# Rework of the last quarter-batch tail: residual added on TensorE, statistics and normalisation read straight from PSUM, work shared among VectorE, ScalarE and GpSimd

A Trainium2 kernel in raw Bass, reviewed for correctness before it was run.

## The reference

~~~python
import numpy as np
import jax
import jax.numpy as jnp
def _softmax(x, axis=-1):
    return jax.nn.softmax(x, axis=axis)
def _gelu(x):
    return jax.nn.gelu(x, approximate=True)
def _silu(x):
    return jax.nn.silu(x)
def _sigmoid(x):
    return jax.nn.sigmoid(x)
def _layernorm(x, axis=-1, eps=1e-05):
    m = jnp.mean(x, axis=axis, keepdims=True)
    v = jnp.var(x, axis=axis, keepdims=True)
    return (x - m) / jnp.sqrt(v + eps)
def _scatter_add(tgt, idx, src, axis=0):
    return tgt.at[idx].add(src)
def _segment_sum(src, seg, n):
    return jax.ops.segment_sum(src, seg, n)
kernel_name = 'mk_adj_resnorm_d1_adj_r2_f619af'
def setup_inputs(seed: int=0):
    np.random.seed(seed)
    _w = jnp.asarray
    def _rec_inputs():
        import jax
        import jax.numpy as jnp
        _gk = jax.random.key(seed)
        x = -0.0002928 + 1 * jax.random.normal(jax.random.fold_in(_gk, 1), (8, 1024, 128), jnp.float32)
        _w = (1.0 + jnp.arange(1024, dtype=jnp.float32)) ** (-0.5)
        _w = _w / _w.mean()
        _pij = jnp.clip(0.015625 * _w[:, None] * _w[None, :], 0.0, 1.0)
        _a = jax.random.uniform(jax.random.fold_in(_gk, 2), (8, 1024, 1024)) < _pij
        adj = _a.astype(jnp.int32)
        return (x, adj)
    x, adj = _rec_inputs()
    def _L0_gnn_setup():
        import jax, jax.numpy as jnp
        import numpy as np
        B, N, D_IN, D_OUT, R = (8, 1024, 128, 128, 4)
        key = jax.random.key(seed)
        k1, k2, k3, k4 = jax.random.split(key, 4)
        x = jax.random.normal(k1, (B, N, D_IN), dtype=jnp.float32)
        adj = jnp.zeros((1,), dtype=jnp.float32)
        relation = jax.random.randint(k2, (B, N, N), 0, R + 1, dtype=jnp.int32)
        weight = jax.random.normal(k3, (R, D_IN, D_OUT), dtype=jnp.float32) * 0.05
        bias = jax.random.normal(k4, (D_OUT,), dtype=jnp.float32) * 0.05
        return {'x': x, 'adj': adj, 'relation': relation, 'weight': weight, 'bias': bias}
    _L0_gnn_all = _L0_gnn_setup()
    _L0_gnn_in = {k: v for k, v in _L0_gnn_all.items() if k in ('adj', 'weight', 'bias')}
    del _L0_gnn_all
    return {'x': x, 'adj': adj, 'L0_gnn_adj': _L0_gnn_in['adj'], 'L0_gnn_weight': _L0_gnn_in['weight'], 'L0_gnn_bias': _L0_gnn_in['bias']}
def reference(x, adj, L0_gnn_adj, L0_gnn_weight, L0_gnn_bias):
    import jax
    import jax.numpy as jnp
    def _L0_gnn_ref(x, adj, relation, weight, bias):
        import jax, jax.numpy as jnp
        import numpy as np
        B, N, D_IN, D_OUT, R = (8, 1024, 128, 128, 4)
        rel_ids = jnp.arange(1, weight.shape[0] + 1, dtype=relation.dtype)
        masks = (relation[None] == rel_ids[:, None, None, None]).astype(x.dtype)
        h = jnp.einsum('rbnm,bmd->rbnd', masks, x)
        y = jnp.einsum('rbnd,rdo->bno', h, weight)
        return y + bias
    x = _layernorm(x + _L0_gnn_ref(x, L0_gnn_adj, adj, L0_gnn_weight, L0_gnn_bias), axis=-1)
    return x
_drawn_inputs = setup_inputs
def setup_inputs(seed=0):
    import zlib
    import numpy as np
    out = dict(_drawn_inputs(seed))
    spreads = {}
    factors = {}
    for name, (base, spread) in spreads.items():
        noise = np.random.default_rng([zlib.crc32(name.encode()), seed]).standard_normal(out[name].shape)
        drawn = base * np.exp(spread * noise) if base else spread * noise
        out[name] = jnp.asarray(drawn.astype(out[name].dtype))
    for name, factor in factors.items():
        out[name] = (out[name] * factor).astype(out[name].dtype)
    return out
~~~

## The kernel before

This version passed the check below.

~~~python
import concourse.bass as bass
from concourse import mybir
from contextlib import ExitStack
WORD = 4
CH = 4
SET = 60.0
CAP = 2.0
FULL = 2048.5
def relational_layer(nc, x, adj, weight, bias, out):
    fp32, fp32r, bf16 = mybir.dt.float32, mybir.dt.float32r, mybir.dt.bfloat16
    code = mybir.dt.float8e5
    i32, u32, u8 = mybir.dt.int32, mybir.dt.uint32, mybir.dt.uint8
    ALU, ACT, AX = mybir.AluOpType, mybir.ActivationFunctionType, mybir.AxisListType
    B, N, D = x.shape
    R = weight.shape[0]
    P = 128
    TILES = N // P
    J = N // (WORD * P)
    O = TILES // CH
    OP = O * P
    HT = 2 * O
    UNITS = CH * B
    HALVES = 2 * B
    NADJ = 8
    NX = 4
    NMASK = 4
    NMT = 4
    NTOTAL = 3
    NBANK = 3
    NTP = 3
    NY = 2
    BANK = 512
    EPS = 1e-5
    LAST = B - 1
    PARTS = (0, 32, 64)
    x_p = x.rearrange("b (p t) d -> b p (t d)", p=P)
    out_p = out.rearrange("b (p t) d -> b p (t d)", p=P)
    adj_p = adj.rearrange("b (p c o) m -> b c p (o m)", p=P, c=CH)
    ctx = ExitStack()
    with ctx:
        def sb(name, shape, dt):
            return ctx.enter_context(nc.sbuf_tensor(name, shape, dt))
        def pb(name, shape, dt):
            return ctx.enter_context(nc.psum_tensor(name, shape, dt))
        def sem(name):
            return ctx.enter_context(nc.semaphore(name))
        adj_sb = sb("adj_sb", [P, NADJ, O * N], i32)
        mask = sb("mask", [P, NMASK, O * N], u8)
        maskT = sb("maskT", [P, NMT, J, WORD, OP], fp32r)
        counts = sb("counts", [P, UNITS], fp32)
        x_sb = sb("x_sb", [P, NX, TILES, D], fp32)
        x_hi = sb("x_hi", [P, 2, TILES, D], fp32r)
        x_lo = sb("x_lo", [P, 2, TILES, D], fp32r)
        h_sb = sb("h_sb", [P, 2, HT, P], fp32)
        w_sb = sb("w_sb", [P, R, D], fp32)
        bias_rows = sb("bias_rows", [P, D], fp32)
        bias_rest = sb("bias_rest", [P, D], fp32)
        bias_fine = sb("bias_fine", [P, D], fp32)
        bias_parts = sb("bias_parts", [P, D], bf16)
        spread = sb("spread", [P, P], bf16)
        identity = sb("identity", [P, P], fp32)
        ones = sb("ones", [P, P], fp32)
        power = sb("power", [P, TILES], fp32)
        total = sb("total", [P, NTOTAL, TILES, D], fp32)
        stats = sb("stats", [P, 2, TILES, 6], fp32)
        mean_var = sb("mean_var", [P, 2, TILES, 2], fp32)
        var_eps = sb("var_eps", [P, 2, TILES], fp32)
        minus_mean = sb("minus_mean", [P, 2, TILES], fp32)
        scale = sb("scale", [P, 2, TILES], fp32)
        shift = sb("shift", [P, 2, TILES], fp32)
        out_sb = sb("out_sb", [P, B, TILES, D], fp32)
        above = sb("above", [P, 2], fp32)
        warm = sb("warm", [P, BANK], bf16)
        scratch = sb("scratch", [P, R * CH + 2], fp32)
        act_scratch = sb("act_scratch", [P, R * CH + 1], fp32)
        flag = sb("flag", [1, 1], i32)
        h_all = adj_sb[:, CH:CH + 2].rearrange("d n w -> d (n w)").bitcast(fp32).rearrange(
            "d (r t p) -> d r t p", r=R, t=TILES)
        h_ps = pb("h_ps", [P, NBANK, BANK], fp32)
        y_ps = pb("y_ps", [P, NY, HT, D], fp32)
        tp_ps = pb("tp_ps", [P, NTP, BANK], fp32)
        weights_loaded = sem("weights_loaded")
        bias_cleared = sem("bias_cleared")
        bias_loaded = sem("bias_loaded")
        bias_split = sem("bias_split")
        const_set = sem("const_set")
        warm_set = sem("warm_set")
        scratch_set = sem("scratch_set")
        x_loaded = [sem(f"x_loaded{s}") for s in range(NX)]
        adj_loaded = [sem(f"adj_loaded{s}") for s in range(NADJ)]
        masked = sem("masked")
        turned = sem("turned")
        expanded = sem("expanded")
        hi_made = sem("hi_made")
        lo_made = sem("lo_made")
        multiplied = sem("multiplied")
        h_copied = sem("h_copied")
        projected = sem("projected")
        added = sem("added")
        measured = sem("measured")
        aggregated = sem("aggregated")
        var_ready = sem("var_ready")
        negated = sem("negated")
        scaled = sem("scaled")
        shifted = sem("shifted")
        normed = sem("normed")
        act_normed = sem("act_normed")
        stored = sem("stored")
        flag_step = sem("flag_step")
        flag_counted = sem("flag_counted")
        flag_ready = sem("flag_ready")
        g_loaded = sem("g_loaded")
        g_hi_made = sem("g_hi_made")
        g_split = sem("g_split")
        g_masked = sem("g_masked")
        g_turned = sem("g_turned")
        g_expanded = sem("g_expanded")
        g_multiplied = sem("g_multiplied")
        g_h_copied = sem("g_h_copied")
        g_projected = sem("g_projected")
        g_added = sem("g_added")
        g_measured = sem("g_measured")
        g_aggregated = sem("g_aggregated")
        g_var_ready = sem("g_var_ready")
        g_scaled = sem("g_scaled")
        g_normed = sem("g_normed")
        g_stored = sem("g_stored")
        ALL = slice(0, TILES)
        HALF = [slice(0, HT), slice(HT, TILES)]
        QUARTER = [slice(c * O, (c + 1) * O) for c in range(CH)]
        def flat(tiles):
            return tiles.rearrange("p t d -> p (t d)")
        def upper(values):
            return values.bitcast(bf16).rearrange("p (d two) -> p two d", two=2)[:, 1, :]
        def load_adj(eng, b, ch, slot, done):
            eng.dma_start(adj_sb[:, slot], adj_p[b, ch]).then_inc(done, 16)
        def load_x(eng, b, slot, done):
            eng.dma_start(flat(x_sb[:, slot]), x_p[b]).then_inc(done, 16)
        def store(eng, b, place, tiles, done):
            eng.dma_start(out_p[b][:, tiles.start * D:tiles.stop * D], flat(out_sb[:, place, tiles])).then_inc(done, 16)
        def take_lo(eng, x_slot, slot, tiles, done, by):
            eng.tensor_tensor(flat(x_lo[:, slot, tiles]), flat(x_sb[:, x_slot, tiles]),
                              flat(x_hi[:, slot, tiles]).bitcast(fp32), ALU.subtract).then_inc(done, by)
        def turn_words(of, bank, done):
            words = of.bitcast(fp32).rearrange("p (o k j) -> p o j k", o=O, j=J)
            for j in range(J):
                for o in range(O):
                    place = (j * O + o) * P
                    last = nc.tensor.transpose(tp_ps[:, bank, place:place + P], words[:, o, j], identity[:, :])
            last.then_inc(done, 1)
        def turned_codes(bank):
            return tp_ps[:, bank].bitcast(code).rearrange("k (j q e) -> k j e q", j=J, e=WORD)
        def part_products(part, slot, places, bank, first, last_part):
            n = (places.stop - places.start) * OP
            for t in range(TILES):
                last = nc.tensor.matmul(h_ps[:, bank, 0:n], (x_hi, x_lo)[part][:, slot, t, :],
                                        maskT[:, places, t // WORD, t % WORD, :],
                                        start=(first and t == 0), stop=(last_part and t == TILES - 1))
            return last
        def spread_bias(y, tiles, first):
            n = tiles.stop - tiles.start
            return nc.tensor.matmul(y[:, 0:n, :], spread[:, :], bias_parts[:, :].unsqueeze(1).to_broadcast([P, n, D]),
                                    start=first, stop=not first, skip_group_check=True)
        def project(h_of, y, relations, tiles, first):
            for n, s in enumerate(range(tiles.start, tiles.stop)):
                for r in range(relations):
                    last = nc.tensor.matmul(y[:, n, :], h_of(r)[:, s], w_sb[:, r, :], start=(first and r == 0 and n == 0),
                                            stop=(not first and r == relations - 1 and s == tiles.stop - 1),
                                            skip_group_check=True)
            return last
        def measure_rows(slot, place, tiles, done, by):
            for s in range(tiles.start, tiles.stop):
                last = nc.vector.bn_stats(stats[:, slot, s, :], total[:, place, s, :])
            last.then_inc(done, by)
        def aggregate_rows(slot, tiles, done, by):
            for s in range(tiles.start, tiles.stop):
                last = nc.vector.bn_aggr(mean_var[:, slot, s, :], stats[:, slot, s, :])
            last.then_inc(done, by)
        def lift_variance(eng, slot, tiles, done, by):
            eng.tensor_scalar(var_eps[:, slot, tiles], mean_var[:, slot, tiles, 1], EPS, None, ALU.add).then_inc(done, by)
        def row_scales(slot, tiles, done, by):
            nc.gpsimd.tensor_tensor(scale[:, slot, tiles], var_eps[:, slot, tiles], power[:, tiles], ALU.pow).then_inc(done, by)
        def normalize(b, slot, place, tiles, done, by):
            for s in tiles:
                last = nc.vector.tensor_scalar(out_sb[:, b, s, :], total[:, place, s, :], mean_var[:, slot, s, 0:1],
                                               scale[:, slot, s:s + 1], ALU.subtract, ALU.mult)
            last.then_inc(done, by)
        block = ctx.enter_context(nc.Block())
        @block.sync
        def _(sp):
            def load_unit(u):
                if u >= NADJ:
                    sp.wait_ge(masked, u - NADJ + 1)
                load_adj(sp, u // CH, u % CH, u % NADJ, adj_loaded[u % NADJ])
            def load_batch(b):
                if b >= NX:
                    sp.wait_ge(added, CH * (b - NX + 1))
                load_x(sp, b, b % NX, x_loaded[b % NX])
            load_unit(0)
            load_batch(0)
            for u in range(1, UNITS):
                load_unit(u)
                if u % CH == (2 if u >= CH else 3) and u // CH + 1 < B:
                    load_batch(u // CH + 1)
            for b in range(LAST):
                sp.wait_ge(normed, CH * (b + 1))
                sp.wait_ge(act_normed, CH * (b + 1))
                store(sp, b, b, ALL, stored)
            sp.wait_ge(normed, CH * LAST + 2)
            sp.wait_ge(act_normed, CH * LAST + 2)
            store(sp, LAST, LAST, HALF[0], stored)
            for c in range(2):
                sp.wait_ge(normed, CH * LAST + 3 + c)
                sp.wait_ge(act_normed, CH * LAST + 3)
                store(sp, LAST, LAST, QUARTER[2 + c], stored)
            sp.wait_ge(flag_ready, 1)
            again = sp.value_load(flag[0:1, 0:1], min_val=0, max_val=P)
            sp.wait_ge(stored, 16 * (LAST + 3))
            with sp.If(again > 0):
                sp.dma_start(w_sb[:, 1:R, :], weight[1:R].rearrange("r d o -> d r o")).then_inc(weights_loaded, 16)
                sp.sem_inc(g_stored, 16)
                with sp.Fori(0, B) as b:
                    sp.wait_ge(g_stored, 16 * (b + 1))
                    load_x(sp, b, 0, g_loaded)
                    for ch in range(CH):
                        load_adj(sp, b, ch, ch, g_loaded)
                    sp.wait_ge(g_normed, b + 1)
                    store(sp, b, 0, ALL, g_stored)
                sp.wait_ge(g_stored, 16 * (B + 1))
            sp.end_ifs()
        @block.gpsimd
        def _(pool):
            nc.gpsimd.memset(warm[:, :], 0.0).then_inc(warm_set, 1)
            nc.gpsimd.memset(bias_rows[:, :], 0.0).then_inc(bias_cleared, 1)
            nc.gpsimd.memset(ones[:, :], 1.0).then_inc(const_set, 1)
            pool.wait_ge(const_set, 1)
            nc.gpsimd.affine_select(identity[:, :], ones[:, :], [[-1, P]], ALU.is_equal, 0.0, base=0,
                                    channel_multiplier=1).then_inc(const_set, 1)
            nc.gpsimd.memset(power[:, :], -0.5).then_inc(const_set, 1)
            nc.gpsimd.memset(spread[:, :], 1.0).then_inc(const_set, 1)
            nc.gpsimd.memset(bias_parts[:, :], 0.0).then_inc(bias_split, 1)
            def split_bias():
                pool.wait_ge(bias_loaded, 16 * len(PARTS))
                nc.gpsimd.tensor_tensor(bias_rest[:, :], bias_rows[:, :], upper(bias_rows[:, :]),
                                        ALU.subtract).then_inc(bias_split, 1)
                pool.wait_ge(bias_split, 2)
                nc.gpsimd.tensor_tensor(bias_fine[:, :], bias_rest[:, :], upper(bias_rest[:, :]),
                                        ALU.subtract).then_inc(bias_split, 1)
            def hi(b):
                pool.wait_ge(x_loaded[b % NX], 16 * (b // NX + 1))
                if b == 1:
                    pool.wait_ge(lo_made, 2)
                else:
                    pool.wait_ge(multiplied, CH * (b - 1))
                nc.gpsimd.tensor_copy(flat(x_hi[:, b % 2]), flat(x_sb[:, b % NX])).then_inc(hi_made, 1)
            def lo_half(b, half):
                pool.wait_ge(hi_made, b + 1)
                pool.wait_ge(masked, CH * b + 2 * half + 1)
                take_lo(nc.gpsimd, b % NX, b % 2, HALF[half], lo_made, 1)
            def scales(b, tiles, count, by):
                pool.wait_ge(aggregated, count)
                if b >= 2:
                    pool.wait_ge(normed, CH * (b - 1))
                    pool.wait_ge(act_normed, CH * (b - 1))
                lift_variance(nc.gpsimd, b % 2, tiles, var_ready, by)
                nc.gpsimd.tensor_scalar(minus_mean[:, b % 2, tiles], mean_var[:, b % 2, tiles, 0], -1.0, 0.0,
                                        ALU.mult, ALU.add).then_inc(negated, by)
                pool.wait_ge(var_ready, count)
                row_scales(b % 2, tiles, scaled, by)
                pool.wait_ge(scaled, count)
                pool.wait_ge(negated, count)
                nc.gpsimd.tensor_tensor(shift[:, b % 2, tiles], minus_mean[:, b % 2, tiles], scale[:, b % 2, tiles],
                                        ALU.mult).then_inc(shifted, by)
            def scales_half(hf):
                scales(hf // 2, HALF[hf % 2], 2 * (hf + 1), 2)
            split_bias()
            hi(1)
            scales_half(0)
            for b in range(1, B):
                if b + 1 < B:
                    hi(b + 1)
                    lo_half(b + 1, 0)
                scales_half(2 * b - 1)
                if b + 1 < B:
                    lo_half(b + 1, 1)
                scales_half(2 * b)
            scales(LAST, QUARTER[2], 2 * (HALVES - 1) + 1, 1)
            pool.wait_ge(aggregated, 2 * HALVES)
            lift_variance(nc.gpsimd, LAST % 2, QUARTER[3], var_ready, 1)
            pool.wait_ge(var_ready, 2 * HALVES)
            row_scales(LAST % 2, QUARTER[3], scaled, 1)
            pool.wait_ge(flag_ready, 1)
            again = pool.value_load(flag[0:1, 0:1], min_val=0, max_val=P)
            with pool.If(again > 0):
                with pool.Fori(0, B) as b:
                    pool.wait_ge(g_hi_made, b + 1)
                    take_lo(nc.gpsimd, 0, 0, ALL, g_split, 1)
                    pool.wait_ge(g_var_ready, b + 1)
                    row_scales(0, ALL, g_scaled, 1)
            pool.end_ifs()
        @block.scalar
        def _(act):
            def expand(u):
                act.wait_ge(turned, u + 1)
                if u >= NMT:
                    act.wait_ge(multiplied, u - NMT + 1)
                nc.scalar.activation(maskT[:, u % NMT], turned_codes(u % NTP), ACT.Copy,
                                     accum_out=counts[:, u:u + 1]).then_inc(expanded, 1)
            def copy_half(hf):
                act.wait_ge(multiplied, 2 * (hf + 1))
                if hf >= 2:
                    act.wait_ge(projected, 2 * (hf - 1))
                nc.scalar.activation(h_sb[:, hf % 2].rearrange("d t p -> d (t p)"), h_ps[:, hf % NBANK],
                                     ACT.Copy).then_inc(h_copied, 2)
            def copy_quarter(hf, c):
                act.wait_ge(multiplied, 2 * hf + c + 1)
                if hf >= 2:
                    act.wait_ge(projected, 2 * (hf - 1))
                nc.scalar.activation(h_sb[:, hf % 2, QUARTER[c]].rearrange("d t p -> d (t p)"),
                                     h_ps[:, (hf + c) % NBANK, 0:OP], ACT.Copy).then_inc(h_copied, 1)
            def finish(b, tiles, count, by):
                act.wait_ge(shifted, count)
                for s in tiles:
                    last = nc.scalar.activation(out_sb[:, b, s, :], total[:, b % NTOTAL, s, :], ACT.Identity,
                                                bias=shift[:, b % 2, s:s + 1], scale=scale[:, b % 2, s:s + 1])
                last.then_inc(act_normed, by)
            def finish_half(hf):
                finish(hf // 2, range(HT * (hf % 2) + 1, HT * (hf % 2) + HT, O), 2 * (hf + 1), 2)
            act.wait_ge(bias_cleared, 1)
            for q in PARTS:
                act.dma_start(bias_rows[q:q + 1, :], bias.unsqueeze(0)).then_inc(bias_loaded, 16)
            act.dma_start(w_sb[:, 0, :], weight[0]).then_inc(weights_loaded, 16)
            expand(0)
            expand(1)
            copy_quarter(0, 0)
            expand(2)
            copy_quarter(0, 1)
            expand(3)
            expand(4)
            expand(5)
            for hf in range(2, HALVES - 1):
                copy_half(hf - 1)
                expand(2 * hf + 2)
                if hf >= 3:
                    finish_half(hf - 3)
                expand(2 * hf + 3)
            copy_half(HALVES - 2)
            finish_half(HALVES - 4)
            copy_quarter(HALVES - 1, 0)
            finish_half(HALVES - 3)
            copy_quarter(HALVES - 1, 1)
            finish_half(HALVES - 2)
            finish(LAST, (HT + 1,), 2 * (HALVES - 1) + 1, 1)
            act.wait_ge(scratch_set, 1)
            act.wait_ge(flag_ready, 1)
            again = act.value_load(flag[0:1, 0:1], min_val=0, max_val=P)
            with act.If(again > 0):
                with act.Fori(0, B) as b:
                    for r in range(R):
                        for half in range(2):
                            for ch in (2 * half, 2 * half + 1):
                                k = CH * R * b + CH * r + ch
                                act.wait_ge(g_turned, k + 1)
                                if r > 0:
                                    act.wait_ge(g_multiplied, 2 * R * b + 2 * r + half - 1)
                                nc.scalar.copy(act_scratch[:, CH * r + ch + 1:CH * r + ch + 2], act_scratch[:, 0:1])
                                nc.scalar.activation(maskT[:, ch], turned_codes(ch % NTP), ACT.Copy).then_inc(g_expanded, 1)
                            act.wait_ge(g_multiplied, 2 * R * b + 2 * r + half + 1)
                            nc.scalar.copy(h_all[:, r, HALF[half]].rearrange("d t p -> d (t p)"),
                                           h_ps[:, half]).then_inc(g_h_copied, 1)
            act.end_ifs()
        @block.vector
        def _(dve):
            nc.vector.memset(act_scratch[:, :], 0.0).then_inc(scratch_set, 1)
            def convert(u):
                dve.wait_ge(adj_loaded[u % NADJ], 16 * (u // NADJ + 1))
                if u >= NMASK:
                    dve.wait_ge(turned, u - NMASK + 1)
                nc.vector.tensor_scalar(mask[:, u % NMASK], adj_sb[:, u % NADJ].bitcast(u32), CAP, SET,
                                        ALU.min, ALU.mult).then_inc(masked, 1)
            def add(b, y, tiles, count, by):
                dve.wait_ge(projected, count)
                if b >= NTOTAL:
                    dve.wait_ge(act_normed, CH * (b - NTOTAL + 1))
                nc.vector.tensor_tensor(total[:, b % NTOTAL, tiles], y, x_sb[:, b % NX, tiles], ALU.add).then_inc(added, by)
            def measure(b, tiles, count, by):
                dve.wait_ge(added, count)
                measure_rows(b % 2, b % NTOTAL, tiles, measured, by)
            def variances(b, tiles, count, by):
                dve.wait_ge(measured, count)
                aggregate_rows(b % 2, tiles, aggregated, by)
            def finish(b, tiles, count, by):
                dve.wait_ge(scaled, count)
                normalize(b, b % 2, b % NTOTAL, tiles, normed, by)
            def add_half(hf):
                add(hf // 2, y_ps[:, hf % NY], HALF[hf % 2], 2 * (hf + 1), 2)
            def measure_half(hf):
                if hf >= 4:
                    dve.wait_ge(shifted, 2 * (hf - 3))
                measure(hf // 2, HALF[hf % 2], 2 * (hf + 1), 2)
                variances(hf // 2, HALF[hf % 2], 2 * (hf + 1), 2)
            def finish_half(hf):
                finish(hf // 2, range(HT * (hf % 2), HT * (hf % 2) + HT, O), 2 * (hf + 1), 2)
            def add_quarter(c):
                add(LAST, y_ps[:, (1 + c) % NY, 0:O], QUARTER[2 + c], 2 * (HALVES - 1) + c + 1, 1)
            def measure_quarter(c):
                count = 2 * (HALVES - 1) + c + 1
                measure(LAST, QUARTER[2 + c], count, 1)
                variances(LAST, QUARTER[2 + c], count, 1)
            def finish_quarter(c, tiles):
                finish(LAST, tiles, 2 * (HALVES - 1) + c + 1, 1)
            def find_others():
                dve.wait_ge(expanded, UNITS)
                nc.vector.reduce_max(above[:, 0:1], counts[:, :], AX.X).then_inc(flag_step, 1)
                dve.wait_ge(flag_step, 1)
                nc.vector.tensor_scalar(above[:, 1:2], above[:, 0:1], FULL, None, ALU.is_gt).then_inc(flag_step, 1)
            def place_bias():
                dve.wait_ge(bias_split, 3)
                for q, part in zip(PARTS, (bias_rows, bias_rest, bias_fine)):
                    last = nc.vector.tensor_copy(bias_parts[q:q + 1, :], upper(part[q:q + 1, :]))
                last.then_inc(bias_split, 1)
            convert(0)
            dve.wait_ge(x_loaded[0], 16)
            nc.vector.tensor_copy(flat(x_hi[:, 0]), flat(x_sb[:, 0])).then_inc(hi_made, 1)
            dve.wait_ge(hi_made, 1)
            take_lo(nc.vector, 0, 0, ALL, lo_made, 2)
            convert(1)
            convert(2)
            place_bias()
            convert(3)
            dve.wait_ge(hi_made, 2)
            take_lo(nc.vector, 1, 1, ALL, lo_made, 2)
            convert(4)
            for hf in range(1, HALVES - 1):
                for u in (2 * hf + 3, 2 * hf + 4):
                    if u < UNITS:
                        convert(u)
                add_half(hf - 1)
                measure_half(hf - 1)
                if hf >= 2:
                    finish_half(hf - 2)
            find_others()
            add_half(HALVES - 2)
            measure_half(HALVES - 2)
            finish_half(HALVES - 3)
            dve.wait_ge(flag_counted, 1)
            nc.vector.tensor_copy(flag[:, :], tp_ps[0:1, 0, 0:1]).then_inc(flag_ready, 1)
            add_quarter(0)
            measure_quarter(0)
            finish_half(HALVES - 2)
            add_quarter(1)
            measure_quarter(1)
            finish_quarter(0, (HT,))
            finish_quarter(1, (HT + O, HT + O + 1))
            dve.wait_ge(flag_ready, 1)
            again = dve.value_load(flag[0:1, 0:1], min_val=0, max_val=P)
            with dve.If(again > 0):
                with dve.Fori(0, B) as b:
                    dve.wait_ge(g_loaded, 16 * (1 + CH) * (b + 1))
                    nc.vector.memset(scratch[:, 0:1], 0.0)
                    nc.vector.tensor_copy(flat(x_hi[:, 0]), flat(x_sb[:, 0])).then_inc(g_hi_made, 1)
                    for r in range(R):
                        for ch in range(CH):
                            if r > 0:
                                dve.wait_ge(g_turned, CH * R * b + CH * r + ch - CH + 1)
                                nc.vector.memset(scratch[:, CH * r + ch:CH * r + ch + 1], 0.0)
                            nc.vector.tensor_scalar(mask[:, ch], adj_sb[:, ch], float(r + 1), SET, ALU.is_equal,
                                                    ALU.mult).then_inc(g_masked, 1)
                    dve.wait_ge(g_projected, 2 * (b + 1))
                    for half in range(2):
                        last = nc.vector.tensor_tensor(total[:, 0, HALF[half]], y_ps[:, half], x_sb[:, 0, HALF[half]], ALU.add)
                    last.then_inc(g_added, 1)
                    dve.wait_ge(g_added, b + 1)
                    measure_rows(0, 0, ALL, g_measured, 1)
                    dve.wait_ge(g_measured, b + 1)
                    nc.vector.memset(scratch[:, R * CH:R * CH + 1], 0.0)
                    aggregate_rows(0, ALL, g_aggregated, 1)
                    dve.wait_ge(g_aggregated, b + 1)
                    lift_variance(nc.vector, 0, ALL, g_var_ready, 1)
                    dve.wait_ge(g_scaled, b + 1)
                    normalize(0, 0, 0, range(TILES), g_normed, 1)
            dve.end_ifs()
        @block.tensor
        def _(pe):
            def turn(u):
                pe.wait_ge(masked, u + 1)
                if u >= NTP:
                    pe.wait_ge(expanded, u - NTP + 1)
                turn_words(mask[:, u % NMASK], u % NTP, turned)
            def project_half(hf):
                if hf >= NY:
                    pe.wait_ge(added, 2 * (hf - NY + 1))
                pe.wait_ge(h_copied, 2 * (hf + 1))
                project(lambda r: h_sb[:, hf % 2], y_ps[:, hf % NY], 1, HALF[0], True)
                spread_bias(y_ps[:, hf % NY], HALF[0], False).then_inc(projected, 2)
            def project_quarter(hf, c):
                pe.wait_ge(added, 2 * (hf - 1 + c))
                spread_bias(y_ps[:, (1 + c) % NY], QUARTER[0], True)
                pe.wait_ge(h_copied, 2 * hf + c + 1)
                project(lambda r: h_sb[:, hf % 2], y_ps[:, (1 + c) % NY], 1, QUARTER[c], False).then_inc(projected, 1)
            def hi_products(hf):
                b = hf // 2
                place = 2 * hf % NMT
                pe.wait_ge(expanded, 2 * hf + 2)
                pe.wait_ge(hi_made, b + 1)
                if hf >= NBANK:
                    pe.wait_ge(h_copied, 2 * (hf - NBANK + 1))
                part_products(0, b % 2, slice(place, place + 2), hf % NBANK, True, False)
            def lo_products(hf):
                b = hf // 2
                place = 2 * hf % NMT
                pe.wait_ge(lo_made, 2 * (b + 1))
                part_products(1, b % 2, slice(place, place + 2), hf % NBANK, False, True).then_inc(multiplied, 2)
            def hi_quarter(hf, c):
                place = (2 * hf + c) % NMT
                pe.wait_ge(expanded, 2 * hf + c + 1)
                pe.wait_ge(hi_made, hf // 2 + 1)
                part_products(0, hf // 2 % 2, slice(place, place + 1), (hf + c) % NBANK, True, False)
            def lo_quarter(hf, c):
                place = (2 * hf + c) % NMT
                pe.wait_ge(lo_made, 2 * (hf // 2 + 1))
                part_products(1, hf // 2 % 2, slice(place, place + 1), (hf + c) % NBANK, False, True).then_inc(multiplied, 1)
            def keep_warm(times):
                for _ in range(times):
                    nc.tensor.matmul(h_ps[:, NBANK - 1, :], warm[:, 0:P], warm[:, :], start=True, stop=True)
            pe.wait_ge(warm_set, 1)
            keep_warm(12)
            pe.wait_ge(const_set, 4)
            turn(0)
            keep_warm(8)
            hi_quarter(0, 0)
            turn(1)
            lo_quarter(0, 0)
            turn(2)
            hi_quarter(0, 1)
            lo_quarter(0, 1)
            turn(3)
            pe.wait_ge(weights_loaded, 16)
            pe.wait_ge(bias_split, 4)
            project_half(0)
            keep_warm(4)
            hi_products(1)
            turn(4)
            lo_products(1)
            turn(5)
            keep_warm(8)
            for hf in range(2, HALVES - 1):
                hi_products(hf)
                if hf == 2:
                    turn(6)
                project_half(hf - 1)
                turn(2 * hf + 3)
                lo_products(hf)
                if 2 * hf + 4 < UNITS:
                    turn(2 * hf + 4)
            hi_quarter(HALVES - 1, 0)
            project_half(HALVES - 2)
            lo_quarter(HALVES - 1, 0)
            hi_quarter(HALVES - 1, 1)
            pe.wait_ge(flag_step, 2)
            nc.tensor.matmul(tp_ps[0:1, 0, 0:1], above[:, 1:2], ones[:, 0:1], start=True, stop=True).then_inc(flag_counted, 1)
            project_quarter(HALVES - 1, 0)
            lo_quarter(HALVES - 1, 1)
            project_quarter(HALVES - 1, 1)
            pe.wait_ge(flag_ready, 1)
            again = pe.value_load(flag[0:1, 0:1], min_val=0, max_val=P)
            with pe.If(again > 0):
                pe.wait_ge(weights_loaded, 32)
                with pe.Fori(0, B) as b:
                    for r in range(R):
                        for half in range(2):
                            for ch in (2 * half, 2 * half + 1):
                                k = CH * R * b + CH * r + ch
                                pe.wait_ge(g_masked, k + 1)
                                if ch >= NTP:
                                    pe.wait_ge(g_expanded, k - NTP + 1)
                                elif r > 0:
                                    pe.wait_ge(g_expanded, k - ch)
                                turn_words(mask[:, ch], ch % NTP, g_turned)
                            pe.wait_ge(g_split, b + 1)
                            pe.wait_ge(g_expanded, CH * R * b + CH * r + 2 * half + 2)
                            if r > 0:
                                pe.wait_ge(g_h_copied, 2 * R * b + 2 * r + half - 1)
                            part_products(0, 0, slice(2 * half, 2 * half + 2), half, True, False)
                            part_products(1, 0, slice(2 * half, 2 * half + 2), half, False, True).then_inc(g_multiplied, 1)
                    pe.wait_ge(g_h_copied, 2 * R * (b + 1))
                    for half in range(2):
                        spread_bias(y_ps[:, half], HALF[0], True)
                        project(lambda r: h_all[:, r], y_ps[:, half], R, HALF[half], False).then_inc(g_projected, 1)
            pe.end_ifs()
_INS = ['x', 'adj', 'L0_gnn_weight', 'L0_gnn_bias']
def kernel(**inputs):
    import numpy as _np
    import concourse.bacc as _bacc
    from concourse import mybir as _mybir
    from concourse.bass_utils import run_bass_kernel_spmd as _run
    nc = _bacc.Bacc("TRN2", target_bir_lowering=False, num_devices=1)
    arrays, args = {}, []
    for name in _INS:
        a = _np.ascontiguousarray(inputs[name])
        arrays[f"in_{name}_dram"] = a
        args.append(nc.dram_tensor(f"in_{name}_dram", a.shape, _mybir.dt.from_np(a.dtype), kind="ExternalInput").ap())
    x = inputs['x']
    out = nc.dram_tensor("out_0_dram", x.shape, _mybir.dt.from_np(_np.dtype(x.dtype)), kind="ExternalOutput").ap()
    relational_layer(nc, *args, out)
    r = _run(nc, [arrays], core_ids=[0])
    return r.results[0]["out_0_dram"]
~~~

## The change

The change shortens the serial tail after the last projection. For the final two row tiles, x is accumulated into PSUM by an identity matmul, so VectorE can take `bn_stats` from `y_ps` without a separate add. VectorE also computes the variance lift and the negated mean itself, and GpSimd only has to raise to the power. ScalarE centres and scales tile 7 while VectorE normalises tile 6, and PE loads the fallback flag before the last projection.

~~~diff
--- before.py
+++ after.py
@@ -104,8 +104,9 @@
         scaled = sem("scaled")
         shifted = sem("shifted")
         normed = sem("normed")
         act_normed = sem("act_normed")
+        centred = sem("centred")
         stored = sem("stored")
         flag_step = sem("flag_step")
         flag_counted = sem("flag_counted")
         flag_ready = sem("flag_ready")
@@ -210,9 +211,9 @@
             sp.wait_ge(act_normed, CH * LAST + 2)
             store(sp, LAST, LAST, HALF[0], stored)
             for c in range(2):
                 sp.wait_ge(normed, CH * LAST + 3 + c)
-                sp.wait_ge(act_normed, CH * LAST + 3)
+                sp.wait_ge(act_normed, CH * LAST + 3 + c)
                 store(sp, LAST, LAST, QUARTER[2 + c], stored)
             sp.wait_ge(flag_ready, 1)
             again = sp.value_load(flag[0:1, 0:1], min_val=0, max_val=P)
             sp.wait_ge(stored, 16 * (LAST + 3))
@@ -284,10 +285,8 @@
                 if b + 1 < B:
                     lo_half(b + 1, 1)
                 scales_half(2 * b)
             scales(LAST, QUARTER[2], 2 * (HALVES - 1) + 1, 1)
-            pool.wait_ge(aggregated, 2 * HALVES)
-            lift_variance(nc.gpsimd, LAST % 2, QUARTER[3], var_ready, 1)
             pool.wait_ge(var_ready, 2 * HALVES)
             row_scales(LAST % 2, QUARTER[3], scaled, 1)
             pool.wait_ge(flag_ready, 1)
             again = pool.value_load(flag[0:1, 0:1], min_val=0, max_val=P)
@@ -323,8 +322,17 @@
                 for s in tiles:
                     last = nc.scalar.activation(out_sb[:, b, s, :], total[:, b % NTOTAL, s, :], ACT.Identity,
                                                 bias=shift[:, b % 2, s:s + 1], scale=scale[:, b % 2, s:s + 1])
                 last.then_inc(act_normed, by)
+            def centre_last(s):
+                act.wait_ge(negated, 2 * HALVES)
+                nc.scalar.activation(total[:, LAST % NTOTAL, s, :], y_ps[:, 0, s - HT - O, :], ACT.Identity,
+                                     bias=minus_mean[:, LAST % 2, s:s + 1]).then_inc(centred, 1)
+            def scale_last(s):
+                act.wait_ge(centred, 1)
+                act.wait_ge(scaled, 2 * HALVES)
+                nc.scalar.activation(out_sb[:, LAST, s, :], total[:, LAST % NTOTAL, s, :], ACT.Copy,
+                                     scale=scale[:, LAST % 2, s:s + 1]).then_inc(act_normed, 1)
             def finish_half(hf):
                 finish(hf // 2, range(HT * (hf % 2) + 1, HT * (hf % 2) + HT, O), 2 * (hf + 1), 2)
             act.wait_ge(bias_cleared, 1)
             for q in PARTS:
@@ -350,8 +358,10 @@
             finish_half(HALVES - 3)
             copy_quarter(HALVES - 1, 1)
             finish_half(HALVES - 2)
             finish(LAST, (HT + 1,), 2 * (HALVES - 1) + 1, 1)
+            centre_last(TILES - 1)
+            scale_last(TILES - 1)
             act.wait_ge(scratch_set, 1)
             act.wait_ge(flag_ready, 1)
             again = act.value_load(flag[0:1, 0:1], min_val=0, max_val=P)
             with act.If(again > 0):
@@ -406,8 +416,22 @@
             def measure_quarter(c):
                 count = 2 * (HALVES - 1) + c + 1
                 measure(LAST, QUARTER[2 + c], count, 1)
                 variances(LAST, QUARTER[2 + c], count, 1)
+            def measure_last():
+                dve.wait_ge(projected, 2 * HALVES)
+                for n, s in enumerate(range(HT + O, TILES)):
+                    last = nc.vector.bn_stats(stats[:, LAST % 2, s, :], y_ps[:, 0, n, :])
+                last.then_inc(measured, 1)
+                variances(LAST, QUARTER[3], 2 * HALVES, 1)
+                dve.wait_ge(aggregated, 2 * HALVES)
+                lift_variance(nc.vector, LAST % 2, QUARTER[3], var_ready, 1)
+                nc.vector.tensor_scalar(minus_mean[:, LAST % 2, QUARTER[3]], mean_var[:, LAST % 2, QUARTER[3], 0], -1.0, 0.0,
+                                        ALU.mult, ALU.add).then_inc(negated, 1)
+            def finish_last(s):
+                dve.wait_ge(scaled, 2 * HALVES)
+                nc.vector.tensor_scalar(out_sb[:, LAST, s, :], y_ps[:, 0, s - HT - O, :], mean_var[:, LAST % 2, s, 0:1],
+                                        scale[:, LAST % 2, s:s + 1], ALU.subtract, ALU.mult).then_inc(normed, 1)
             def finish_quarter(c, tiles):
                 finish(LAST, tiles, 2 * (HALVES - 1) + c + 1, 1)
             def find_others():
                 dve.wait_ge(expanded, UNITS)
@@ -447,12 +471,11 @@
             nc.vector.tensor_copy(flag[:, :], tp_ps[0:1, 0, 0:1]).then_inc(flag_ready, 1)
             add_quarter(0)
             measure_quarter(0)
             finish_half(HALVES - 2)
-            add_quarter(1)
-            measure_quarter(1)
+            measure_last()
             finish_quarter(0, (HT,))
-            finish_quarter(1, (HT + O, HT + O + 1))
+            finish_last(HT + O)
             dve.wait_ge(flag_ready, 1)
             again = dve.value_load(flag[0:1, 0:1], min_val=0, max_val=P)
             with dve.If(again > 0):
                 with dve.Fori(0, B) as b:
@@ -492,11 +515,17 @@
                     pe.wait_ge(added, 2 * (hf - NY + 1))
                 pe.wait_ge(h_copied, 2 * (hf + 1))
                 project(lambda r: h_sb[:, hf % 2], y_ps[:, hf % NY], 1, HALF[0], True)
                 spread_bias(y_ps[:, hf % NY], HALF[0], False).then_inc(projected, 2)
+            def place_x(b, y, tiles):
+                pe.wait_ge(x_loaded[b % NX], 16 * (b // NX + 1))
+                nc.tensor.matmul(y[:, 0:O, :], identity[:, :], x_sb[:, b % NX, tiles, :], start=False, stop=False,
+                                 skip_group_check=True)
             def project_quarter(hf, c):
                 pe.wait_ge(added, 2 * (hf - 1 + c))
                 spread_bias(y_ps[:, (1 + c) % NY], QUARTER[0], True)
+                if c == 1:
+                    place_x(LAST, y_ps[:, (1 + c) % NY], QUARTER[2 + c])
                 pe.wait_ge(h_copied, 2 * hf + c + 1)
                 project(lambda r: h_sb[:, hf % 2], y_ps[:, (1 + c) % NY], 1, QUARTER[c], False).then_inc(projected, 1)
             def hi_products(hf):
                 b = hf // 2
@@ -560,11 +589,11 @@
             pe.wait_ge(flag_step, 2)
             nc.tensor.matmul(tp_ps[0:1, 0, 0:1], above[:, 1:2], ones[:, 0:1], start=True, stop=True).then_inc(flag_counted, 1)
             project_quarter(HALVES - 1, 0)
             lo_quarter(HALVES - 1, 1)
-            project_quarter(HALVES - 1, 1)
             pe.wait_ge(flag_ready, 1)
             again = pe.value_load(flag[0:1, 0:1], min_val=0, max_val=P)
+            project_quarter(HALVES - 1, 1)
             with pe.If(again > 0):
                 pe.wait_ge(weights_loaded, 32)
                 with pe.Fori(0, B) as b:
                     for r in range(R):
~~~

## The check

The check is the build for the chip, then a run in the instruction-level simulator with its race detector on. The run must end, and the outputs must be finite and agree with the reference within bounds. The ways it can end:

A. it passes
B. a data race: two accesses to the same memory (SBUF, PSUM or DRAM) that nothing orders, a PSUM bank conflict among them
C. a semaphore race: a wait that different increments can meet, or an increment or clear that is not ordered with a wait and can change what the wait sees
D. deadlock or hang: instructions wait on each other for ever, whether the build finds the cycle, the simulator stops, or the run times out
E. NaN or inf turns up in an output or on the way
F. wrong values: finite, but they differ from the reference by more than the check allows
G. a read of memory that was never written or still holds another tile's data, or an access out of bounds
H. the build refuses the kernel: no space, an operand or instruction that the hardware rules do not allow, or a check of the builder such as low-precision accumulation
I. the chip stops the program with an error

## The review, before the run

Constants: UNITS=32, HALVES=16, HT=4, O=2, LAST=7. QUARTER[2] is tiles 4–5 and QUARTER[3] is tiles 6–7.

**`var_ready` and `negated` (least trusted).** Before the change only GpSimd incremented these two. Now `measure_last` on VectorE adds one to each.
- GpSimd stands at 30 after half 14. It then runs `scales(LAST, QUARTER[2], 2 * (HALVES - 1) + 1, 1)`, which increments `var_ready` and `negated` once each and waits for 31 on both.
- VectorE's `var_ready` increment must therefore come after GpSimd's quarter-2 increment, or 31 can be reached by the wrong one.
- VectorE's chain to its `lift_variance` is: `projected` 32 (PE), its own `measured` and `aggregated` 32, and earlier `scaled` 30 in `finish_half(HALVES - 2)`.
- PE's side needs `added` 30, `flag_ready`, `x_loaded[3]` and `h_copied` 32. ScalarE's `copy_quarter(HALVES - 1, 1)` follows only `shifted` 28.
- None of these includes GpSimd's quarter-2 `lift_variance`. The wait that would, `scaled` 31 in `finish_quarter(0, (HT,))`, stands after `measure_last()`.
- So if GpSimd is late, VectorE's quarter-3 increment takes `var_ready` from 30 to 31. `pool.wait_ge(var_ready, count)` can then pass before var_eps of quarter 2 is written.
- In likely timing GpSimd goes first, so values would come out right, but only timing ensures it.
- The older shared counters are ordered. `hi(1)` waits for `lo_made` 2 before incrementing `hi_made`. GpSimd's first `lo_made` increment waits for `masked` 9, after VectorE's last one. `bias_split` goes 3 then 4 through a wait.
- The waits for 32 (`var_ready` on GpSimd, `negated` on ScalarE) need every increment and are sound.

**PSUM bank 0 of `y_ps`.** PE writes it after `added` 30, when half 14 has been read. VectorE's `bn_stats` waits for `projected` 32.
- Afterwards ScalarE's `centre_last` reads column block 1 on `negated` 32, and VectorE's `finish_last` reads block 0 on `scaled` 32. `finish_last` does not wait for `centred`, so nothing orders these reads.
- The Trainium skill's PSUM page says reads by two engines of one bank and quadrant collide even at different columns. This is a second suspicion, but it comes later than the `var_ready` increment and is read against read.

**Counts.**
- `added` now ends at 31; the largest wait is 31, in `measure_quarter(0)`.
- `normed` goes 30, 31, 32 and `act_normed` goes 30, 31, 32. Both match `CH * LAST + 3 + c`, and the four tiles of the two last stores are covered.
- `scaled` reaches 32. `shifted` ends at 31 with no wait above that.

**Deadlock.** PE's flag load now precedes the last projection. VectorE writes the flag before `add_quarter(0)`, needing `projected` 30 and `flag_counted`, both earlier in PE's stream. There is no cycle.

**Buffers used again.**
- VectorE's writes to `var_eps` and `minus_mean` slot 1 follow batch 5's reads. GpSimd's half-14 scales waited for `act_normed` 24, and VectorE waited for `scaled` 30.
- `total` slot 1 tile 7 was last used by batch 4. ScalarE's own read and VectorE's measurement of it are both earlier.
- `x_sb` slot 3 is covered by `x_loaded[3]` at 32 and is not reloaded on the normal path.

**Shapes and accumulation.** `place_x` has a 128×128 fp32 identity against [128, 2, 128], giving 256 columns in one bank. `spread_bias` starts exactly those columns, the next matmuls accumulate, and the final projection stops the group. Row `p` of tile `t` matches in `x_p` and `adj_p`.

**Operands.** VectorE and ScalarE may read fp32 PSUM. ScalarE's pointer bias and scale are ordinary operands; `Copy` with a pointer scale carries a small build risk.

**Numerics.** Subtract the mean, then multiply by the scale, on both engines. The identity matmul returns x, and the mask code 60 is 1.0 in the 8-bit format. No NaN source or unwritten read appears in the intended order.

Chances: A 17%, B 17%, C 58%, D 2%, E 1%, F 1%, G 1%, H 2%, I 1%.

Forecast: C.

## The result

The version failed with a semaphore race.

~~~text
SemaphoreRace: DVE (I-1183) increments semaphore 130:var_ready from 31 to 32 and is not ordered after Pool (I-426)'s wait for it >= 31, which can be met by Pool (I-423) (incremented it to 31) and also by this update: on hardware the wait may pass after either.
~~~

## The repair

A later version passed the same check. Against the failing version:

~~~diff
--- before.py
+++ after.py
@@ -105,6 +105,8 @@
         shifted = sem("shifted")
         normed = sem("normed")
         act_normed = sem("act_normed")
+        last_lifted = sem("last_lifted")
+        last_negated = sem("last_negated")
         centred = sem("centred")
         stored = sem("stored")
         flag_step = sem("flag_step")
@@ -286,7 +288,7 @@
                     lo_half(b + 1, 1)
                 scales_half(2 * b)
             scales(LAST, QUARTER[2], 2 * (HALVES - 1) + 1, 1)
-            pool.wait_ge(var_ready, 2 * HALVES)
+            pool.wait_ge(last_lifted, 1)
             row_scales(LAST % 2, QUARTER[3], scaled, 1)
             pool.wait_ge(flag_ready, 1)
             again = pool.value_load(flag[0:1, 0:1], min_val=0, max_val=P)
@@ -324,7 +326,7 @@
                                                 bias=shift[:, b % 2, s:s + 1], scale=scale[:, b % 2, s:s + 1])
                 last.then_inc(act_normed, by)
             def centre_last(s):
-                act.wait_ge(negated, 2 * HALVES)
+                act.wait_ge(last_negated, 1)
                 nc.scalar.activation(total[:, LAST % NTOTAL, s, :], y_ps[:, 0, s - HT - O, :], ACT.Identity,
                                      bias=minus_mean[:, LAST % 2, s:s + 1]).then_inc(centred, 1)
             def scale_last(s):
@@ -424,10 +426,11 @@
                 last.then_inc(measured, 1)
                 variances(LAST, QUARTER[3], 2 * HALVES, 1)
                 dve.wait_ge(aggregated, 2 * HALVES)
-                lift_variance(nc.vector, LAST % 2, QUARTER[3], var_ready, 1)
+                lift_variance(nc.vector, LAST % 2, QUARTER[3], last_lifted, 1)
                 nc.vector.tensor_scalar(minus_mean[:, LAST % 2, QUARTER[3]], mean_var[:, LAST % 2, QUARTER[3], 0], -1.0, 0.0,
-                                        ALU.mult, ALU.add).then_inc(negated, 1)
+                                        ALU.mult, ALU.add).then_inc(last_negated, 1)
             def finish_last(s):
+                dve.wait_ge(centred, 1)
                 dve.wait_ge(scaled, 2 * HALVES)
                 nc.vector.tensor_scalar(out_sb[:, LAST, s, :], y_ps[:, 0, s - HT - O, :], mean_var[:, LAST % 2, s, 0:1],
                                         scale[:, LAST % 2, s:s + 1], ALU.subtract, ALU.mult).then_inc(normed, 1)
~~~

## Which parts matter

Each of these was run through the same check:

- only the part of the repair at lines 108 to 108 (from `centred = sem("centred")`) of the failing version: failed with a semaphore race, as before
- the repair without its part at lines 289 to 289 (from `pool.wait_ge(var_ready, 2 * HALVES)`) of the failing version: deadlocked ("DeadlockException: Deadlock detected! / simulate(): machine quiescent with 8 timeline(s) still parked — deadlock: /   core 0 I-1189: parked on SemWait { wait: SyncWait { sync_type: semaphore, id: 132, ant_name: Some("scaled"), wait_mode: sem_ge_imm, wait_value: Some(32), wait_reg: None }, receive_overhead_ns: 7 }")
- the repair without its part at lines 327 to 327 (from `act.wait_ge(negated, 2 * HALVES)`) of the failing version: deadlocked ("DeadlockException: Deadlock detected! / simulate(): machine quiescent with 6 timeline(s) still parked — deadlock: /   core 0 I-1188: parked on SemWait { wait: SyncWait { sync_type: semaphore, id: 138, ant_name: Some("centred"), wait_mode: sem_ge_imm, wait_value: Some(1), wait_reg: None }, receive_overhead_ns: 11 }")
- the repair without its part at lines 427 to 431 (from `lift_variance(nc.vector, LAST % 2, QUARTER[3], var_ready, 1)`) of the failing version: failed with a semaphore race, as before

## Why

**The fault.** Two engines count on one semaphore, and a wait stands between their increments.

Counted on `var_ready`:
- GpSimd alone runs the halves up to half 14. That is 15 halves at 2 each, so the count is 30.
- GpSimd then runs `scales(LAST, QUARTER[2], 2 * (HALVES - 1) + 1, 1)`. Its `lift_variance` adds 1, to 31, and `pool.wait_ge(var_ready, count)` waits for 31 ahead of `row_scales`.
- In the failing version VectorE also adds 1, through `lift_variance(nc.vector, LAST % 2, QUARTER[3], var_ready, 1)` in `measure_last`.

The message fits this. Pool's I-423 is the increment to 31, and Pool's I-426 carries the wait for 31. DVE's I-1183 is `measure_last`'s increment, because VectorE has no other on `var_ready`. In the simulated run GpSimd came first, so VectorE took the count from 31 to 32.

Nothing forces that order. Before its increment, VectorE waits in turn for:
- `scaled` 30, in `finish_half(HALVES - 2)`;
- `projected` 32;
- `measured` 32 and `aggregated` 32, both its own.

`projected` 32 rests on `h_copied` 32. ScalarE raises that in `copy_quarter(HALVES - 1, 1)`, before it waits for `shifted` 30 or 31. None of these needs GpSimd's quarter-2 work. If GpSimd is late, VectorE's increment takes 30 to 31, and the wait can pass before GpSimd's own `lift_variance` is complete.

Before the change GpSimd made every increment of `var_ready`. The one to 32 followed the wait for 31 in its own stream.

`negated` also had two writers, but there GpSimd first passes its wait for `scaled` 31, which only its own later `row_scales` raises. GpSimd waits for 31 before it makes `shift`, and VectorE also added 1. The message does not name `negated`.

**The repair.** The hunk at lines 427 to 431 takes VectorE's increments off `var_ready` and `negated` and puts them on `last_lifted` and `last_negated`. Each new semaphore has one increment, and each old one has a single writer again. Only GpSimd's own increment can now meet a wait for 31. This cures the fault: the ambiguous wait no longer exists. Without this hunk the race came back.

The changes at lines 289 and 327 move the consumers to the new semaphores. They do not remove the race, but the cure needs them:
- **Without 289.** GpSimd's wait for `var_ready` 32 stands ahead of the `row_scales` for `QUARTER[3]` that raises `scaled` to 32. `var_ready` ends at 31, so GpSimd never gets there. On VectorE, `finish_last`'s wait for `scaled` 32 stands after its `lift_variance`. VectorE therefore waits for GpSimd, as does ScalarE in `scale_last`. The message shows a wait for `scaled` 32 but not its engine.
- **Without 327.** ScalarE's wait for `negated` 32 stands ahead of the `centre_last` activation that raises `centred`, and `negated` ends at 31. VectorE's wait for `centred` stands at the head of `finish_last`, so VectorE waits for ScalarE. The parked wait for `centred` must be VectorE's, since ScalarE's own comes after the wait it is stuck on.

The declarations at line 108 alone changed nothing.

**Not settled.** The new `dve.wait_ge(centred, 1)` orders two PSUM reads and has no part in the reported race. It lies in the same hunk as the increments and was not run apart. Whether the check would object to those unordered reads is not shown. Nor was the repair run with only one of `last_lifted` and `last_negated`.

`place_x`, the moved `value_load` and the `act_normed` wait with `+ c` stay in the version that passed, so they do not bring the race by themselves.

## On a chip

By the code, the semaphore race could do harm if GpSimd runs late: the wait for 31 could pass on VectorE's increment, and `scale` for tiles 4 and 5 of the last batch could be taken from an old `var_eps`, giving wrong rows. Whether GpSimd would really read stale data there is not shown, since the Trainium skill's GPSIMD page measures stale reads where a different core wrote the data, and here each core reads partitions it wrote itself. Separately, the skill's PSUM page says that ScalarE and VectorE reads of one bank and quadrant at once raise a collision error, and the failing version leaves `centre_last` and `finish_last` unordered on such a bank.

## The review in hindsight

The review was right in both the letter and the place. The step that decided it was listing VectorE's waits on the way to its new increment and finding that "None of these includes GpSimd's quarter-2 `lift_variance`." It then noted that the wait which would supply the order, "`scaled` 31 in `finish_quarter(0, (HT,))`, stands after `measure_last()`."

It started from the right question, namely which counters had gained a second writer: "Before the change only GpSimd incremented these two." It also compared them with the older shared counters `hi_made`, `lo_made` and `bias_split`, and found the order that each of those has.

It judged that GpSimd would probably go first and that values would come out right. The message agrees about the order, with Pool's increment giving 31 and VectorE's 32. The review did not let that likely timing close the suspicion.

Its second suspicion, the unordered PSUM reads, matches a wait that the repair adds. No run shows whether the check would have reported it.

## What to carry to other kernels

When work moves from one engine to another and keeps its semaphore, list every wait below the final count. For each, ask whether the new engine's increment could meet it in place of the old engine's. A wait for the full total cannot pass before every increment has come, but an intermediate wait that the new engine's increment could meet in place of the old engine's needs that increment to be ordered after it or after the increments it counts. A separate semaphore for the moved step keeps the new engine's increment out of those waits, but every consumer of that step must move too: here each consumer left on the old count deadlocked.
